# A change to a kernel

A Trainium2 kernel in Tile. Each change is traced through the code before it is run; then its result is given, and at the end why.

## The inputs

The reference program's inputs, by name, type and shape:

~~~text
x: float32 [1, 256, 64, 64]
L0_conv_Wq: float32 [256, 256]
L0_conv_Wk: float32 [256, 256]
L0_conv_Wv: float32 [256, 256]
L0_conv_Wout: float32 [256, 768]
L0_conv_bout: float32 [256]
L1_conv_w_in: float32 [256, 256]
L1_conv_b_in: float32 [256]
L1_conv_dw_w: float32 [256, 1, 3, 3]
L1_conv_dw_b: float32 [256]
L1_conv_ln_g: float32 [256]
L1_conv_ln_b: float32 [256]
L1_conv_w_off: float32 [256, 144]
L1_conv_b_off: float32 [144]
L1_conv_w_mask: float32 [256, 72]
L1_conv_b_mask: float32 [72]
L1_conv_w_out: float32 [256, 256]
L1_conv_b_out: float32 [256]
L1_conv_bn_g: float32 [256]
L1_conv_bn_b: float32 [256]
L1_conv_bn_mean: float32 [256]
L1_conv_bn_var: float32 [256]
L2_attn_wq_w: float32 [256, 256]
L2_attn_wq_b: float32 [256]
L2_attn_wk_w: float32 [256, 256]
L2_attn_wk_b: float32 [256]
L2_attn_wv_w: float32 [256, 256]
L2_attn_wv_b: float32 [256]
L2_attn_wo_w: float32 [256, 256]
L2_attn_wo_b: float32 [256]
L2_attn_wg_w: float32 [1, 1024]
L2_attn_wg_b: float32 [1]
L2_attn_kv_norm_scale: float32 [1, 8, 1, 32, 32]
L2_attn_qk_norm_scale: float32 [1, 8, 1]
L2_ffn_router_w: float32 [8, 256]
L2_ffn_w1: float32 [8, 256, 256]
L2_ffn_b1: float32 [8, 256]
L2_ffn_w2: float32 [8, 256, 256]
L2_ffn_b2: float32 [8, 256]
L3_attn_Wq: float32 [256, 256]
L3_attn_bq: float32 [256]
L3_attn_Wk: float32 [256, 256]
L3_attn_bk: float32 [256]
L3_attn_Wv: float32 [256, 256]
L3_attn_bv: float32 [256]
L3_ffn_Wg: float32 [256, 8]
L3_ffn_bg: float32 [8]
L3_ffn_W1: float32 [8, 256, 1024]
L3_ffn_b1: float32 [8, 1024]
L3_ffn_W2: float32 [8, 1024, 256]
L3_ffn_b2: float32 [8, 256]
~~~

## The kernel

This version passes the check below. Parts that the changes do not touch are left out, as marked.

~~~python
from contextlib import ExitStack
import numpy as np
import concourse.bass as bass
import concourse.tile as tile
from concourse import mybir
from concourse.ap import dram_disjoint_views
from concourse.masks import make_identity
F32 = mybir.dt.float32
BF16 = mybir.dt.bfloat16
I32 = mybir.dt.int32
AF = mybir.ActivationFunctionType
ALU = mybir.AluOpType
# ... lines 13 to 15 left out
P = 128
C = 256
HW = 64
N = HW * HW
NT = N // P
NB = 512
NBLK = N // NB
TPB = NB // P
NH = 8
D = C // NH
NE = 8
PT = 9
GP = NH * PT
PADW = HW + 2
HH = HW // 2
HROWS = HH + 2
VW = HW + 4
WINS = (64, 32, 16)
TR, TCOL = 8, 16
HC = TCOL // 2
NU = HW // HC
# ... lines 37 to 39 left out
MT = 2 * P
# ... lines 41 to 54 left out
PR = {}
# ... lines 56 to 65 left out
def bc(ap, axis, n):
    ap = ap.unsqueeze(axis)
    shape = list(ap.shape)
    shape[axis] = n
    return ap.to_broadcast(shape)
class Net:
# ... lines 72 to 75 left out
    def constants(self, pool):
# ... lines 77 to 88 left out
        nc.gpsimd.affine_select(out=self.grp, in_=self.grp, pattern=[[-8, 16], [0, 8]], base=0,
                                channel_multiplier=1, compare_op=ALU.is_ge, fill=0.0)
        nc.gpsimd.affine_select(out=self.grp, in_=self.grp, pattern=[[8, 16], [0, 8]], base=7,
# ... lines 92 to 94 left out
    def weights(self, pool, names):
        for i, name in enumerate(names):
# ... lines 97 to 101 left out
    def rows(self, pool, first, last):
        lo, hi = PR[first].start, PR[last].stop
        pr = pool.tile([P, hi - lo], F32, tag=f"pr_{first}", name="pr", bufs=1)
        self.nc.scalar.dma_start(out=pr, in_=self.A["pr"][lo:hi].partition_broadcast(P))
        for name, at in PR.items():
            if lo <= at.start and at.stop <= hi:
                self.r[name] = pr[:, at.start - lo : at.stop - lo]
    def par(self, name, i=0, n=1):
        at = PP[name].start + i
# ... lines 111 to 113 left out
    def mm(self, out, pairs):
        for i, (lhsT, rhs) in enumerate(pairs):
            self.nc.tensor.matmul(out, lhsT, rhs, start=(i == 0), stop=(i == len(pairs) - 1))
    def rstd(self, pool, var, eps, tag):
# ... lines 118 to 121 left out
        nc.vector.reciprocal(r, r)
        return r
    def group_norm(self, x, dst):
        nc, tc = self.nc, self.tc
        with tc.tile_pool(name="gn", bufs=1) as pool:
# ... lines 127 to 135 left out
            for a, b in zip(dst(0), dst(1)):
                nc.vector.tensor_scalar(*a, mean[:, 0:1], r[:, 0:1], ALU.subtract, ALU.mult)
# ... lines 138 to 153 left out
    def layer_norm(self, pool, x, out, eps, on_act=False):
        nc = self.nc
        to = lambda i: out[i] if isinstance(out, list) else out[:, i, :]
# ... lines 157 to 165 left out
        nc.vector.reciprocal(r, r)
# ... lines 167 to 169 left out
        for i in range(n):
            if on_act:
                nc.scalar.activation(to(i), x[:, i, :], AF.Identity, bias=shift[:, i : i + 1], scale=r[:, i : i + 1])
            else:
                nc.vector.tensor_scalar(to(i), x[:, i, :], mv[:, i, 0:1], r[:, i : i + 1], ALU.subtract, ALU.mult)
        return r, (shift if on_act else None)
    def to_channels(self, ps_pool, tag, src, dst, *more, on_act=False):
        nc = self.nc
        for k in range(2):
            ps = ps_pool.tile([P, NB], F32, tag=tag, name="tr_ps")
            for i in range(TPB):
                for z, a in enumerate((src,) + more):
                    nc.tensor.matmul(ps[:, i * P : (i + 1) * P], a[:, i, k * P : (k + 1) * P], self.ident, is_transpose=True,
                                     start=(i == 0 and z == 0), stop=(i == TPB - 1 and z == len(more)))
            if k == 0 or on_act:
                nc.scalar.copy(dst[:, k, :], ps)
            else:
                nc.vector.tensor_copy(dst[:, k, :], ps)
    def consts0(self, pool):
        nc = self.nc
        self.head_at = pool.tile([P, NBLK, 4 * NBLK], F32, tag="head_at", name="head_at")
        nc.gpsimd.memset(self.head_at, 0.0)
# ... lines 192 to 198 stand in the diff
        nc = self.nc
        it_i = tmp.tile([P, 1], I32, tag="it_i", name="m_it")
        nc.gpsimd.iota(it_i, pattern=[[0, 1]], base=0, channel_multiplier=1)
        h_i = tmp.tile([P, 1], I32, tag="h_i", name="m_hi")
        nc.vector.tensor_scalar(h_i, it_i, 6, 3, ALU.logical_shift_right, ALU.logical_shift_left)
        c_i = tmp.tile([P, 1], I32, tag="c_i", name="m_ci")
        nc.vector.tensor_single_scalar(c_i, it_i, HC - 1, ALU.bitwise_and)
        w_i = tmp.tile([P, 1], I32, tag="w_i", name="m_wi")
        nc.vector.tensor_tensor(w_i, c_i, h_i, ALU.bitwise_or)
        r_i = tmp.tile([P, 1], I32, tag="r_i", name="m_ri")
        nc.vector.tensor_scalar(r_i, it_i, 3, TR - 1, ALU.logical_shift_right, ALU.bitwise_and)
        t_i = tmp.tile([P, 1], I32, tag="t_i", name="m_ti")
        nc.vector.tensor_single_scalar(t_i, it_i, 3, ALU.logical_shift_right)
        q_i = tmp.tile([P, TCOL], I32, tag="q_i", name="m_qi")
        nc.gpsimd.iota(q_i, pattern=[[1, TCOL]], base=0, channel_multiplier=0)
        qf = tmp.tile([P, TCOL], F32, tag="qf", name="m_q")
        nc.vector.tensor_copy(qf, q_i)
        def ahead(k_i, n):
            kf = tmp.tile([P, 1], F32, tag="kf", name="m_k")
# ... lines 218 to 221 left out
        d_row, d_col, d_tall, d_half = ahead(r_i, TR), ahead(w_i, TCOL), ahead(t_i, TR), ahead(c_i, HC)
        def inside(out, d, at, ws):
            lo, hi = float(-(ws // 2) - at), float(ws // 2 - 1 - at)
            nc.vector.tensor_single_scalar(out, d, lo, ALU.is_ge)
            nc.vector.scalar_tensor_tensor(out, d, hi, out, ALU.is_le, ALU.mult)
        M = {}
        for ws, nr, n in ((32, 2, 10), (16, 1, 14)):
            rows = tmp.tile([P, 3, TR], F32, tag="rows", name="m_rows")
            cols = tmp.tile([P, 5, TCOL], F32, tag="cols", name="m_cols")
            for i, di in enumerate((-nr, 0, nr)):
                inside(rows[:, i], d_row, TR * di, ws)
            for j in range(5):
                inside(cols[:, j], d_col, TCOL * (1 - j % 3), ws)
            halves = cols.rearrange("p j (h c) -> p (j h) c", c=HC)
            full = pool.tile([P, 3, n, TR, HC], BF16, tag=f"mask{ws}", name=f"mask{ws}")
            for to, of, m in ((0, 0, 10),) if ws == 32 else ((2, 1, 4), (8, 1, 3), (11, 2, 3)):
                for i in range(3):
                    nc.gpsimd.tensor_tensor(full[:, i, to : to + m], bc(bc(rows[:, i], 1, m), 3, HC), bc(halves[:, of : of + m], 2, TR), ALU.mult)
            M[ws] = full.rearrange("p i j r c -> p i j (r c)")
        for to, of in ((0, 0), (6, 4)):
            nc.gpsimd.tensor_copy(M[16][:, :, to : to + 2], bc(M[32][:, 1, of : of + 2], 1, 3))
        rows = tmp.tile([P, 10, TR], F32, tag="rows10", name="m_rows")
        for i in range(10):
            inside(rows[:, i], d_tall, -TR * (i - 4), 64)
        cols = tmp.tile([P, 2, HC], F32, tag="cols2", name="m_cols")
        for s, du in enumerate((-4, 4)):
            inside(cols[:, s], d_half, HC * du, 64)
        full = pool.tile([P, 2, 10, TR, HC], BF16, tag="mask_c", name="mask_c")
        for s in range(2):
            nc.gpsimd.tensor_tensor(full[:, s], bc(rows, 3, HC), bc(bc(cols[:, s], 1, TR), 1, 10), ALU.mult)
        M["c"] = full.rearrange("p s i r c -> p s i (r c)")
        rows = tmp.tile([P, 2, TR], F32, tag="rows2", name="m_rows")
        for s, di in enumerate((-4, 4)):
            inside(rows[:, s], d_row, TR * di, 64)
        hf = tmp.tile([P, 1], F32, tag="hf", name="m_h")
        nc.vector.tensor_copy(hf, h_i)
        near = tmp.tile([P, 10], F32, tag="near", name="m_near")
        nc.vector.memset(near, 1.0)
        nc.vector.tensor_scalar(near[:, 0:2], hf.to_broadcast([P, 2]), 0.0, None, ALU.is_equal)
        nc.vector.tensor_scalar(near[:, 8:10], hf.to_broadcast([P, 2]), 0.0, None, ALU.is_gt)
        full = pool.tile([P, 2, 10, TR, HC], BF16, tag="mask_r", name="mask_r")
        for s in range(2):
            nc.gpsimd.tensor_tensor(full[:, s], bc(bc(rows[:, s], 1, 10), 3, HC), bc(bc(near, 2, TR), 3, HC), ALU.mult)
        M["r"] = full.rearrange("p s i r c -> p s i (r c)")
        return M
    def layer0(self, xc, x, xd, done):
        nc, tc = self.nc, self.tc
        mom = self.mom
        with tc.tile_pool(name="l0", bufs=1) as pool, tc.tile_pool(name="l0d", bufs=1, space=DRAM) as dpool:
            q = [pool.tile([P, N], F32, tag=f"q{hf}", name=f"l0_q{hf}") for hf in range(2)]
            k = [pool.tile([P, N], F32, tag=f"k{hf}", name=f"l0_k{hf}") for hf in range(2)]
            v = pool.tile([P, NT, P], F32, tag="v", name="l0_v")
            dram = lambda nm, shape: [dpool.tile(shape, F32, tag=f"{nm}{hf}", name=f"l0_{nm}{hf}") for hf in range(2)]
            vd, fard, neard = dram("vd", [NT, P, P]), dram("fard", [P, NBLK, NU, D]), dram("neard", [P, NBLK, 4, D])
            od = dram("od", [P, NBLK, NU, P // 2])
            recd = dpool.tile([2, 3 * D, NB], F32, tag="recd", name="l0_recd")
            with tc.tile_pool(name="l0m", bufs=1) as tmp:
                M = self.masks0(pool, tmp)
            with tc.tile_pool(name="l0y", bufs=1) as ypool:
                self.consts0(ypool)
                y = ypool.tile([P, 2, N], F32, tag="y", name="l0_y")
                tiled = lambda a: a.rearrange("p (i u r c) -> p i r u c", i=NBLK, u=NU, r=TR)
                raster = lambda a: a.rearrange("p (i r u c) -> p i r u c", i=NBLK, r=TR, u=NU)
                self.group_norm(xc, lambda m: [(tiled(y[:, m])[:, i], raster(xc[:, m])[:, i]) for i in range(NBLK)])
                done()
                with (
                    tc.tile_pool(name="l0g", bufs=1) as gpool,
                    tc.tile_pool(name="l0a", bufs=2) as wp,
# ... lines 290 to 300 stand in the diff
                tc.tile_pool(name="l0_ps", bufs=1, space=PSUM) as ps,
            ):
# ... lines 303 to 317 stand in the diff
                self.later, self.second = [], []
                with tc.manual_schedule(engines={mybir.EngineType.PE}):
                    for hf in range(2):
                        go = [None, lambda: nc.sync.dma_start(out=v, in_=vd[1].rearrange("t p c -> p t c"))][hf]
                        done = [lambda: tall(1), lambda: None][hf]
                        self.half0(hf, q[hf], k[hf], v, vt, fard[hf], neard[hf], od[hf], recd[hf], M, bd, x, xd, st, wp, ps, go, done)
                    for go in self.second:
                        go()
                    while self.later:
                        self.later.pop(0)()
# ... lines 328 to 348 stand in the diff
                for j in range(2):
                    t = nb * TPB + i + j
                    self.mm(p[:, j].rearrange("p a c -> p (a c)"),
                            [(y[:, kt, t * P : (t + 1) * P], w["w_kv0"][:, kt, cols]) for kt in range(2)])
                nc.scalar.activation(kt4[:, i : i + 2, :], p[:, :, 0, :], AF.Sigmoid)
                ps_v.append(p[:, :, 1, :].rearrange("p t (h c) -> p t h c", c=D))
                nc.scalar.activation(sq[:, i : i + 2], ps_v[-1], AF.Square)
# ... lines 356 to 381 stand in the diff
            add(ends, first(a, 0, 1), first(a, 1, 1))
            two = out[:, 1:7:5]
            add(two, first(a, 2, 1), first(a, 3, 1))
            add(ends, ends, two)
            for i in range(1, 4):
                add(out[:, i], out[:, i - 1], a[:, i + 3])
                add(out[:, 7 - i], out[:, 8 - i], a[:, 4 - i])
        add(pairs, S[:, :, 0::2], S[:, :, 1::2])
        add(near[:, :7], pairs[:, :7], pairs[:, 1:])
        add(near[:, 7], pairs[:, 7], pairs[:, 6])
        add(near[:, 1:7], near[:, 1:7], pairs[:, :6])
        nc.sync.dma_start(out=neard, in_=near)
        seven(R, S)
# ... lines 395 to 441 stand in the diff
        def states(wi, n, src):
            b = bd[wi][n % 2]
            for h in range(4):
                hp = slice(h * D, (h + 1) * D)
                nc.sync.dma_start(out=b[hp, :, hp], in_=src[hp])
            return b
        q4 = q.rearrange("p (i u n) -> p i u n", i=NBLK, u=NU)
        k4 = k.rearrange("p (i u n) -> p i u n", i=NBLK, u=NU)
        wide = lambda i, j, qs, n: (lambda hp: k[hp, (4 * i + j) * P : (4 * i + j + 1) * P], lambda hp: v[:, 4 * i + j, hp], qs, n)
        rcp = {}
        def norms(I, wis):
            for wi in wis:
                b = wp.tile([P, NB], F32, tag="rcp", name="l0_rcp")
                at = wi * D + 4 * I
                nc.sync.dma_start(out=b, in_=bc(recd[at : at + 4, :], 1, D))
                rcp.setdefault(I, {})[wi] = b
        for u in range(NU):
            s, uk = (1, u + 4) if u < 4 else (0, u - 4)
            b = states(0, u, fard[:, :, u, :])
            kt = wp.tile([P, NBLK, HB], F32, tag="kc", name="l0_kc")
            nc.sync.dma_start(out=kt, in_=k4[:, :, uk, :])
            kt = kt.rearrange("p i n -> p (i n)")
            jobs = []
            for ik in range(4):
                i0, i1 = max(0, 2 * ik - 4), min(NBLK - 1, 2 * ik + 5)
                n = i1 - i0 + 1
                piece = (lambda hp, ik=ik, kt=kt: kt[hp, ik * P : (ik + 1) * P], lambda hp, ik=ik, uk=uk: vt[:, ik, uk, hp],
                         q4[:, i0 : i1 + 1, u, :], n)
                mask = M["c"][:, s, i0 - 2 * ik + 4 : i1 - 2 * ik + 5, :]
                jobs.append(([piece], self.plain(HB, mask), [("a", HB, 0, n, i0, 1, 0, 1)]))
            def keep(accs, u=u):
                o = wp.tile([P, NBLK, HB], F32, tag="far", name="l0_o64")
                nc.scalar.copy(o.rearrange("p i n -> p (i n)"), accs["a"])
                nc.sync.dma_start(out=od[:, :, u, :], in_=o)
            self.region0({"a": (HB, [(b[:, i, :], q4[:, i, u, :], i) for i in range(NBLK)])}, jobs, wp, ps, keep, go if u == 0 else None)
        for I in range(NBLK):
            rows_of = lambda part, got={}, I=I: lambda accs: self.out_rows(hf, I, accs, got.get("o"), rcp[I], x, xd, st, wp, ps, part)
            norms(I, (0,))
            got = {}
            def cols_of(got=got, I=I):
                got["o"] = wp.tile([P, NU, HB], F32, tag="far", name="l0_far")
                nc.sync.dma_start(out=got["o"], in_=od[:, I])
            di, s = (4, 1) if I < 4 else (-4, 0)
            at = lambda j, u0, n: wide(I + di, j, q4[:, I, u0 : u0 + n, :], n)
            jobs = []
            for pieces, mask in (
                ([(3, 4, 4), (0, 0, 4)], bc(M["r"][:, s, 4, :], 1, NU)),
                ([(1, 0, 7), (0, 4, 1)], M["r"][:, s, 2:10, :]),
                ([(3, 3, 1), (2, 1, 7)], M["r"][:, s, 0:8, :]),
            ):
                jobs.append(([at(*p) for p in pieces], self.plain(HB, mask),
                             [("a", HB, z, n, u0, 1, sum(p[2] for p in pieces[:z]), 1) for z, (_, u0, n) in enumerate(pieces)]))
            self.region0({"a": (HB, [])}, jobs, wp, ps, rows_of(0, got), cols_of)
            if I == 0:
                done()
            norms(I, (1, 2))
            b = states(1, I, neard[:, I])
            jobs = []
            for di in (-2, 2, -1, 0, 1):
                if not 0 <= I + di < NBLK:
                    continue
                at = lambda j, t0, n: wide(I + di, j, q4[:, I, 2 * t0 : 2 * (t0 + n), :], 2 * n)
                edge = M[32][:, 1 + di // 2 if abs(di) == 2 else 1]
                both = M[16][:, 1 + di] if abs(di) < 2 else None
                if abs(di) == 2:
                    jobs.append(([at(0, 0, 2), at(3, 2, 2)], self.plain(P, edge[:, 2:10]), [("b", P, 0, 2, 0, 1, 0, 1), ("b", P, 1, 2, 2, 1, 2, 1)]))
                    for j in (1, 2):
                        jobs.append(([at(j, j - 1, 3)], self.plain(P, edge[:, 0:6]), [("b", P, 0, 3, j - 1, 1, 0, 1)]))
                else:
                    ends = self.halves(edge, P)[:, 0:3:2]
                    jobs.append(([at(3, 2, 2), at(0, 0, 2)],
                                 [("v", P, slice(0, 4, 3), ends, slice(0, 2)), ("v", HB, slice(1, 7), both[:, 8:14], slice(4, 10)),
                                  ("v3", P, slice(0, 4, 3), ends, slice(0, 2)),
                                  ("g2", P, slice(0, 4, 3), ends, slice(0, 2)), ("g", HB, slice(1, 7), both[:, 8:14], slice(4, 10))],
                                 [("b", P, 0, 1, 2, 1, 0, 1), ("b", P, 1, 1, 1, 1, 1, 1), ("c", HB, 0, 3, 5, 1, 4, 1), ("c", HB, 1, 3, 0, 1, 7, 1)]))
                    for j in (1, 2):
                        jobs.append(([at(j, j - 1, 3)],
                                     [("v", None, None, both[:, 0:8], slice(0, 2)), ("v3", P, slice(0, 3, 2), ends, slice(0, 4, 3)),
                                      ("g2", None, None, both[:, 0:8], slice(0, 2)), ("g3", HB, slice(1, 5), both[:, 2:6], slice(2, 6))],
# ... lines 521 to 531 left out
    def plain(self, kind, mask):
        n = mask.shape[1] * (P // 2) // kind
        mask = self.halves(mask, kind)
        return [("v", kind, slice(0, n), mask, slice(0, n)), ("g", kind, slice(0, n), mask, slice(0, n))]
    def region0(self, full, jobs, wp, ps, after, before=None):
        nc = self.nc
        HB = P // 2
        accs, seen = {}, {nm: {f[2] for f in fs} for nm, (_, fs) in full.items()}
        left = {nm: sum(o[0] == nm for job in jobs for o in job[2]) for nm in full}
        heads = [(pair, j, slice((2 * pair + j) * D, (2 * pair + j + 1) * D)) for j in range(2) for pair in range(2)]
        def first(i):
            pieces, parts, _ = jobs[i]
            n = sum(p[3] for p in pieces)
            s = {}
            for z, (key, _, qs, m) in enumerate(pieces):
                at = sum(p[3] for p in pieces[:z])
                for pair, j, hp in heads:
                    if z == 0:
                        s[pair, j] = ps.tile([P, NU, HB], F32, tag="s", name="l0_s", bufs=6)[:, :n, :]
                    nc.tensor.matmul(s[pair, j][:, at : at + m, :], key(hp), qs[hp], start=(z == 0), stop=(z == len(pieces) - 1))
# ... lines 552 to 554 left out
            to = lambda pair, j, kind, at: self.halves(sms[pair][:, j, :8] if kind is None else sms[pair][:, j], kind)[:, at]
# ... lines 556 to 572 left out
        def second(i, sms):
            pieces, _, subs = jobs[i]
# ... lines 575 to 582 left out
            for nm, wide, z, t, at, step, of, skip in subs:
                left[nm] -= 1
                to = [at + step * y for y in range(t)]
# ... lines 586 to 606 left out
    def out_rows(self, hf, I, accs, o64, rcp, x, xd, st, wp, ps, part):
# ... lines 608 to 616 left out
        cols = slice(I * NB, (I + 1) * NB)
# ... lines 618 to 626 left out
        def project(m):
            def go():
                p = ps.tile([P, NB], F32, tag="cx", name="l0_x_ps")
                self.mm(p, [(w["w_out0"][:, wi * 2 + hf, m * P : (m + 1) * P], o[:, wi, :]) for wi in range(3)])
                pv = p.rearrange("p (u r c) -> p u r c", u=NU, r=TR)
                xv = xs[:, m, :].rearrange("p (r u c) -> p u r c", r=TR, u=NU)
                nc.vector.tensor_add(xv, xv, pv)
                if hf == 1:
                    nc.vector.bn_stats(st[m][:, I, :], xs[:, m, :])
                if m == 1:
                    nc.sync.dma_start(out=xd.rearrange("m p n -> p m n")[:, :, cols], in_=xs)
# ... lines 638 to 648 left out
    def layer1(self, t, xd):
        nc, tc = self.nc, self.tc
        with tc.tile_pool(name="l1", bufs=1) as pool:
# ... lines 652 to 656 left out
            with tc.tile_pool(name="l1g", bufs=3) as gpool:
                mean, r = self.group_scale(gpool, self.mom)
                nc.vector.tensor_sub(mean, mean, self.par("bout0", 0, 2))
                for i in range(NBLK):
# ... lines 661 to 663 left out
                    for h in range(2):
                        lo, hi = max(TR * i, 0 if h == 0 else HH - 1), min(TR * i + TR, HH + 1 if h == 0 else HW)
# ... lines 666 to 672 left out
            with (
                tc.tile_pool(name="l1v", bufs=1) as vpool,
                tc.tile_pool(name="l1d", bufs=1, space=DRAM) as dpool,
# ... lines 676 to 679 left out
    def layer1_near(self, y, t, xd, pool, dpool, wp, ps):
        nc, w = self.nc, self.w
        bn_s, bn_t = self.bn(pool)
        vt = dpool.tile([VW, VW, C], F32, tag="vt", name="vt")
        zero = pool.tile([P, 2 * C], F32, tag="zero", name="zero")
        nc.gpsimd.memset(zero, 0.0)
        for at in (0, VW - 2):
# ... lines 687 to 689 left out
        def values(b):
            vs = wp.tile([P, TPB, C], F32, tag="vs", name="l1_v", bufs=2)
            for i in range(0, TPB, 2):
                p = ps.tile([P, 2, C], F32, tag="acc", name="l1_v_ps", bufs=2)
                for j in range(2):
                    r = b * TPB + i + j
                    for kt in range(2):
                        for h in range(2):
                            nc.tensor.matmul(p[h * HW : (h + 1) * HW, j, :], y[:, kt, h, r + 1, 1 : HW + 1],
                                             w["w_in1"][:, kt, :], start=(kt == 0), stop=(kt == 1))
                nc.vector.tensor_add(vs[:, i : i + 2, :], p, bc(self.row("b_in"), 1, 2))
            for h in range(2):
                r0 = HH * h + b * TPB + 2
                nc.sync.dma_start(out=vt[2 : HW + 2, r0 : r0 + TPB, :], in_=vs[h * HW : (h + 1) * HW])
# ... lines 704 to 714 left out
        with self.tc.manual_schedule(engines={mybir.EngineType.PE}):
# ... lines 716 to 752 left out
    def near_offsets(self, b, y, wp, ps):
        nc, w = self.nc, self.w
        R = TPB
# ... lines 756 to 773 left out
        def norm():
# ... lines 775 to 778 left out
            for i in range(2):
                n.append(wp.tile([P, 2, C], F32, tag="n", name="l1_n"))
# ... lines 781 to 783 left out
        def turn(i):
            fT.append(wp.tile([P, 2, 2, P], F32, tag="fT", name="fT"))
# ... lines 786 to 799 left out
    def near_weights(self, b, om, spare, wp):
        nc = self.nc
        R, K3 = TPB, 3 * NH
# ... lines 803 to 838 left out
        def rows(dy):
            ts = [term(dy - ky, ky) for ky in range(3) if 0 <= dy - ky < 3]
# ... lines 841 to 849 left out
    def near_products(self, b, xd, t, wg, vks, chunk, bn_s, bn_t, wp, ps):
        nc, w = self.nc, self.w
        R = TPB
        sx = wp.tile([P, 2, 2, R, HW], F32, tag="sx", name="l1_sx")
        held = {}
# ... lines 855 to 864 left out
        def unit(r, dy):
# ... lines 866 to 874 left out
            if dy == 4:
                pr = held["pr4"]
            else:
                pr = wp.tile([P, 5, NH, D], F32, tag="pr", name="l1_pr", bufs=3)
# ... lines 879 to 906 left out
    def layer1_any(self, xc, t):
        nc, tc, w = self.nc, self.tc, self.w
        with (
            tc.tile_pool(name="l1a", bufs=1) as pool,
            tc.tile_pool(name="l1ad", bufs=1, space=DRAM) as dpool,
        ):
# ... lines 913 to 922 left out
            ):
# ... lines 924 to 928 left out
                for i in range(NPOS // P):
                    pt = tpool.tile([P, NH, 4, D], F32, tag="pt", name="pt")
                    for dy in range(2):
                        ps = ps_t.tile([P, 2, C], F32, tag="ps", name="pt_ps")
# ... lines 933 to 938 left out
                        dst = pt[:, :, 2 * dy : 2 * dy + 2, :]
# ... lines 940 to 949 left out
    def deform(self, xc, ypad, table, pool):
# ... lines 951 to 962 left out
        base = pool.tile([P, 2, T4, GP], F32, tag="base", name="base")
# ... lines 964 to 969 left out
        with (
            tc.tile_pool(name="l1aw", bufs=1) as wp,
            tc.tile_pool(name="l1ag", bufs=2) as gpool,
            tc.tile_pool(name="l1a_ps", bufs=2, space=PSUM) as ps,
        ):
            for b in range(NBLK):
# ... lines 976 to 999 left out
                near = wp.tile([P, 2, T4, GP], I32, tag="near", name="near")
# ... lines 1001 to 1009 left out
                at = wp.tile([P, T4, GP], F32, tag="at", name="at")
# ... lines 1011 to 1024 left out
                right = wp.tile([P, T4, GP], F32, tag="right", name="right")
# ... lines 1026 to 1074 left out
    def attn2(self, t, S):
        nc, tc = self.nc, self.tc
        with tc.tile_pool(name="a2", bufs=1) as pool:
            A = {}
            A["qk"] = pool.tile([P, NT, 2 * C], F32, tag="qk", name="a2_qk")
# ... lines 1080 to 1093 left out
            ):
                self.rows(wp, "b_qkv2", "b_qkv2")
                stages = [self.attn2_project(b, t, A, wg_bd, wp, ps) for b in range(NBLK)]
                go = lambda b, *names: [stages[b][nm]() for nm in names if 0 <= b < NBLK]
# ... lines 1098 to 1125 left out
    def kv_blocks(self, pool, kv_bd, wg_bd):
# ... lines 1127 to 1135 left out
        for h in range(4):
            hp = slice(h * D, (h + 1) * D)
# ... lines 1138 to 1147 left out
    def attn2_project(self, b, t, A, wg_bd, wp, ps):
        nc, w = self.nc, self.w
        tiles = slice(b * TPB, (b + 1) * TPB)
        pairs = slice(2 * b, 2 * b + 2)
        heads = lambda x: x.rearrange("p t (h d) -> p t h d", d=D)
        of = lambda nm: A[nm].rearrange("p a s h -> p s a h")[:, pairs]
        by_tile = lambda x: x.rearrange("p (s a) h -> p s a h", a=2)
        q, k, v = A["qk"][:, tiles, 0:C], A["qk"][:, tiles, C:], A["v"][:, tiles, :]
        vT = A["vT"][:, :, b * NB : (b + 1) * NB]
        room = lambda: wp.tile([P, TPB, C], F32, tag="room", name="a2_room", bufs=3)
        held = {}
# ... lines 1159 to 1170 left out
        def lengths():
            ss = wp.tile([P, 2, TPB, NH], F32, tag="ss", name="a2_ss")
# ... lines 1173 to 1203 left out
            nc.scalar.copy(of("gate"), by_tile(g))
# ... lines 1205 to 1209 left out
    def attn2_fac(self, A):
        nc, tc = self.nc, self.tc
        NS, L = NT // 2, 2 * P
# ... lines 1213 to 1215 left out
        ):
# ... lines 1217 to 1222 left out
            rows = ps.tile([P, 2, 2, P], F32, tag="rows", name="a2_rows")
# ... lines 1224 to 1229 left out
            def carry(ends, scan, first):
                R = pool.tile([P, len(ends), NS], F32, tag="R", name="a2_R")
# ... lines 1232 to 1285 left out
    def attn2_sum(self, t, A, ked, wp, ps, route):
        nc, w = self.nc, self.w
        tri = self.triangle(wp)
        qTs, sms, before, cTs = {}, {}, {}, {}
        two = lambda u: slice(2 * u, 2 * u + 2)
        keys = lambda ti: A["qk"][:, ti, C:]
# ... lines 1292 to 1299 left out
                    nc.tensor.transpose(p[:, m, j, :], A["qk"][:, 2 * u + j, m * P : (m + 1) * P], self.ident)
            qTs[u] = wp.tile([P, 2, 2, P], F32, tag="qT", name="a2_qT")
            nc.scalar.copy(qTs[u], p)
        def scores(u):
            sms[u] = []
            for pair in range(2):
                s = ps.tile([P, 2, 2, 2, P], F32, tag="s", name="a2_s", bufs=2)
                for m in range(2):
                    for j in range(2):
                        for i in range(2):
                            hp = slice((2 * pair + i) * D, (2 * pair + i + 1) * D)
# ... lines 1311 to 1322 left out
                before[ti + 1] = wp.tile([P, 2, P], F32, tag="before", name="a2_before", bufs=4)
# ... lines 1324 to 1327 left out
        def context(u):
            c = ps.tile([P, 2, 2, P], F32, tag="c", name="a2_c_ps")
            def earlier(j, first):
                for m in range(2):
                    for h in range(4):
                        hp = slice(h * D, (h + 1) * D)
                        nc.tensor.matmul(c[hp, m, j, :], before[2 * u + j][hp, m, hp], qTs[u][hp, m, j, :], start=(first and m == 0), stop=False)
            def within(j, first):
                for m in range(2):
                    for h in range(4):
                        hp = slice(h * D, (h + 1) * D)
# ... lines 1339 to 1362 left out
        with self.tc.manual_schedule(engines={mybir.EngineType.PE}):
# ... lines 1364 to 1386 left out
    def attn2_any(self, t):
        nc, tc, w = self.nc, self.tc, self.w
        with tc.tile_pool(name="a2", bufs=1) as pool:
            ctxt = pool.tile([P, NT, C], F32, tag="ctxt", name="ctxt")
            sim = pool.tile([P, NT, NH], F32, tag="sim", name="sim")
            gate = pool.tile([P, NT, NH], F32, tag="gate", name="gate")
# ... lines 1393 to 1398 left out
            ):
                for b in range(NBLK):
                    tiles = slice(b * TPB, (b + 1) * TPB)
# ... lines 1402 to 1411 left out
    def attn2_chunks(self, t, ctxt, sim, gate):
# ... lines 1413 to 1418 left out
        ):
# ... lines 1420 to 1427 left out
            for b in range(NBLK):
                tiles = slice(b * TPB, (b + 1) * TPB)
# ... lines 1430 to 1448 left out
                ss = wp.tile([P, TPB, 2 * NH], F32, tag="ss", name="a2_ss")
# ... lines 1450 to 1472 left out
                    before = wp.tile([P, 2, P], F32, tag="before", name="a2_before")
# ... lines 1474 to 1497 left out
    def attn2_scans(self, sim, gate, fac):
# ... lines 1499 to 1502 left out
        ):
            rows = []
# ... lines 1505 to 1542 left out
        self.before = pool.tile([P, P], F32, tag="before", name="before")
# ... lines 1544 to 1557 left out
        self.base = pool.tile([P, NE], F32, tag="base", name="base")
# ... lines 1559 to 1564 left out
    def top2(self, pool, lg, hot, w, e1):
        nc = self.nc
        T = lg.shape[1]
# ... lines 1568 to 1595 left out
        tiles = slice(t0, t0 + T)
        small = lambda p: p[:, : T * NE].rearrange("p (i e) -> p i e", e=NE)
        flat = lambda a: a.rearrange("p i e -> p (i e)")
# ... lines 1599 to 1637 left out
        at = room("f_at")[:, :T]
# ... lines 1639 to 1643 left out
        nc.vector.tensor_copy(S["to"][:, :, tiles], place)
# ... lines 1645 to 1681 left out
        rows = tl([NE], "rows")
# ... lines 1683 to 1813 left out
        tiles = list(tiles)
        nc.scalar.activation(wp.tile([P, 1], F32, tag="g", name="f_gelu", bufs=1), self.one, AF.Gelu)
        ld = {i: load(i) for i in tiles[:ahead]}
        xT = turn(ld[tiles[0]][0])
        to = where(tiles[0], ld[tiles[0]][0])
# ... lines 1819 to 1868 left out
    def attn3(self, t, S):
# ... lines 1870 to 1872 left out
        with (
            tc.tile_pool(name="a3", bufs=1) as pool,
            tc.tile_pool(name="a3d", bufs=1, space=DRAM) as dpool,
        ):
# ... lines 1877 to 1899 left out
            ):
# ... lines 1901 to 1908 left out
                def add(b):
                    y = room()[:, : 2 * TPB * C].rearrange("p (r i c) -> p r i c", r=2, c=C)
                    self.outputs(b, y)
                    part = t[:, b * TPB : (b + 1) * TPB, :]
                    for r in range(2):
                        nc.vector.tensor_tensor(part, part, y[:, r], ALU.add)
# ... lines 1915 to 1980 left out
                    kt = wp.tile([P, 8, P], F32, tag="kt", name="a3_kt", bufs=4)
# ... lines 1982 to 1996 left out
                def scores(g):
# ... lines 1998 to 2001 left out
                    A = {i: kt[:, z, :] for i, z in zip(range(1, 8), (1, 3, 7, 2, 4, 5, 6))}
# ... lines 2003 to 2026 left out
                def values(g):
                    b, j = divmod(g, NPAIR)
                    if j == 0:
                        acc[b] = [ps.tile([P, 2, QB], F32, tag=f"o{z}", name=f"a3_o{z}_ps") for z in "abcd"]
                    ra, rb, rc, rd = acc[b]
                    e, et = es.pop(g)
                    for out, i, right, side in (
                        (ra[:, 0], 2, e[:, 0], 0), (ra[:, 1], 3, et[:, 2], 1), (rd[:, 0], 0, e[:, 3], 2), (rb[:, 0], 4, et[:, 0], 0),
                        (rb[:, 1], 5, et[:, 1], 1), (rc[:, 0], 6, e[:, 2], 0), (rc[:, 1], 1, et[:, 3], 1),
                    ):
                        nc.tensor.matmul(out, vs[:, j, i, :], right, start=(j == 0 and side != 1), stop=(j == NPAIR - 1 and side != 0))
                    if j == NPAIR - 1:
                        oT = oTs[b] = wp.tile([P, 2, 2, QB], F32, tag="oT", name="a3_oT", bufs=1)
                        flat = oT.rearrange("p m h n -> p (m h) n")
                        u1, u2 = small("u1"), small("u2")
                        nc.scalar.copy(u1, ra[:, 0])
                        nc.vector.tensor_tensor(u2, u1, ra[:, 1], ALU.add)
                        together(u1, u2, rd[:, 0], rb, rc, flat[:, 0], flat[:, 1:3], flat[:, 3])
# ... lines 2045 to 2197 left out
    def run(self, x, out):
        tc, nc = self.tc, self.nc
        with tc.tile_pool(name="const", bufs=1) as cpool, ExitStack() as left:
# ... lines 2201 to 2208 left out
            dpool = left.enter_context(tc.tile_pool(name="imgd", bufs=1, space=DRAM))
# ... lines 2210 to 2279 left out
    cols = lambda a: a.reshape(-1, P).T
    w_om = cat([i["L1_conv_w_off"], i["L1_conv_w_mask"]], 1)
    b_om = cat([i["L1_conv_b_off"], i["L1_conv_b_mask"]])
    at = np.arange(2 * GP).reshape(NH, PT, 2).transpose(2, 1, 0).reshape(-1)
# ... lines 2284 to 2320 left out
    pr = {
        "ln_g": i["L1_conv_ln_g"], "ln_b": i["L1_conv_ln_b"],
        "b_om": b_om, "b_omp": b_om[by_point],
        "b_qkv2": cat([i["L2_attn_wq_b"], i["L2_attn_wk_b"], i["L2_attn_wv_b"]]),
        "qk_scale": i["L2_attn_qk_norm_scale"].reshape(-1), "wg_b": i["L2_attn_wg_b"],
        "bv3": i["L3_attn_bv"], "bg3": i["L3_ffn_bg"], "b_in": i["L1_conv_b_in"], "wo_b": i["L2_attn_wo_b"],
# ... lines 2327 to 2329 left out
def kernel(**inputs):
# ... lines 2331 to 2335 left out
    A = {}
    feed = {}
    for name, a in arrays.items():
        A[name] = nc.dram_tensor(f"in_{name}", a.shape, mybir.dt.from_np(a.dtype), kind="ExternalInput").ap()
# ... lines 2340 to 2345 left out
~~~

## The check

Each version is built for the chip and then run in the instruction-level simulator with its race detector on. The run must end, and the outputs must be finite and agree with the reference within bounds. A version can fail by a data race, a semaphore race, a deadlock, NaN or inf, wrong values, a read of memory that it has not written, or a refusal by the build. The simulator fills memory that was never written with NaN and refuses most reads of bytes that still belong to an earlier tile. Tile gives a tile its slot at its first write; tiles of one tag take their slots in the order in which the code first writes them, while other ready work may be reordered; a deadlock over slots is found when the kernel is built. The race detector takes semaphore waits and drains, with what follows from them, as order. Queue order serves between TensorE's matmuls and transposes, except in the row-tile case below; on another engine it does not order a compute instruction's write after an earlier compute instruction's read, whatever the distance. It also counts as data races, when nothing orders them, two engines on one PSUM bank and 32-partition quadrant, reads included; two matmuls from different row tiles of one tiling mode into one bank and quadrant; and two Pool instructions in which different Q7 cores both read or both write the same 16 partitions, the cores being counted from each operand's start partition. A wait on an engine's compute instruction covers its earlier compute instructions. Most reads of SBUF or PSUM bytes last written under another tensor's name are refused, padding included.

## Change 1, to the kernel above

~~~diff
--- before.py
+++ after.py
@@ -192,7 +192,7 @@
         for h in range(4):
             flat = self.head_at[h * D : (h + 1) * D].rearrange("p a b -> p (a b)")
             nc.gpsimd.memset(flat[:, h : h + 36 * (NBLK - 1) + 1 : 36], 1.0)
-        self.gate = pool.tile([P, TR, HW], F32, tag="gate", name="gate")
+        self.gate = pool.tile([P, TR, HW + 1], F32, tag="gate", name="gate")
         nc.gpsimd.memset(self.gate, 1.0)
         nc.gpsimd.memset(self.gate[:, :, 0:1], 0.0)
     def masks0(self, pool, tmp):
@@ -290,11 +290,14 @@
                     tc.tile_pool(name="l0a_ps", bufs=2, space=PSUM) as ps,
                 ):
                     self.weights(ypool, ["w_qk0", "w_kv0"])
-                    for hf in range(2):
-                        S = gpool.tile([P, NBLK, NU, D], F32, tag="S", name="l0_S")
-                        self.project0(hf, y, q[hf], k[hf], None if hf else v, vd[hf], S, wp, ps)
-                        self.sums0(S, fard[hf], neard[hf], gpool)
-                        self.norms0(q[hf], k[hf], recd[hf], gpool, wp, ps)
+                    T = gpool.tile([P, HW + 1, HW + 1], F32, tag="T", name="l0_T")
+                    nc.gpsimd.memset(T[:, 0, :], 0.0)
+                    nc.gpsimd.memset(T[:, 1:, 0:1], 0.0)
+                    ET = mybir.EngineType
+                    with tc.manual_schedule(engines={ET.PE, ET.DVE, ET.Activation, ET.Pool}):
+                        for hf in range(2):
+                            S = gpool.tile([P, NBLK, NU, D], F32, tag=f"S{hf}", name="l0_S")
+                            self.prep0(hf, y, q[hf], k[hf], None if hf else v, vd[hf], S, fard[hf], neard[hf], recd[hf], T, gpool, wp, ps)
             with (
                 tc.tile_pool(name="l0o", bufs=1) as wop,
                 tc.tile_pool(name="l0w", bufs=2) as wp,
@@ -303,15 +306,14 @@
                 vt = wop.tile([P, 4, NU, P], F32, tag="vt", name="l0_vt")
                 def tall(hf):
                     by_rows = vd[hf].rearrange("(i b j) (h n) c -> b n i j h c", b=2, j=4, h=2)
-                    for b in range(2):
-                        for i in range(4):
-                            (nc.sync, nc.scalar)[b].dma_start(
-                                out=vt[b * HW : (b + 1) * HW, i].rearrange("p (j h) c -> p j h c", h=2), in_=by_rows[b][:, i])
+                    for u in (4, 5, 6, 7, 0, 1, 2, 3):
+                        for b in range(2):
+                            (nc.sync, nc.scalar)[b].dma_start(out=vt[b * HW : (b + 1) * HW, :, u], in_=by_rows[b][:, :, u // 2, u % 2])
                 tall(0)
                 self.weights(wop, ["w_out0"])
                 bd = [[wp.tile([P, (NU, 4)[wi], P], F32, tag=f"bd{wi}{i}", name=f"l0_bd{wi}", bufs=1) for i in range(2)] for wi in range(2)]
                 for b in bd[0] + bd[1]:
-                    nc.gpsimd.memset(b, 0.0)
+                    (nc.vector if b is bd[0][0] else nc.gpsimd).memset(b, 0.0)
                 self.zero = wop.tile([P, CX], I32, tag="zero", name="zero")
                 nc.gpsimd.memset(self.zero, 0)
                 st = [pool.tile([P, NBLK, 6], F32, tag=f"st{m}", name="l0_st") for m in range(2)]
@@ -328,21 +330,32 @@
                 for m in range(2):
                     nc.vector.bn_aggr(mom[:, m, :], st[m])
                     nc.vector.tensor_add(mom[:, m, 0:1], mom[:, m, 0:1], self.par("bout0", m))
-    def project0(self, hf, y, q, k, v, vd, S, wp, ps):
+    def prep0(self, hf, y, q, k, v, vd, S, fard, neard, recd, T, pool, wp, ps):
         nc, w = self.nc, self.w
-        for dst, base in ((k, C), (q, 0)):
+        blk = lambda nb: slice(nb * NB, (nb + 1) * NB)
+        def channels(dst, nb, base, also=None):
+            p = ps.tile([P, NB], F32, tag="qk", name="l0_qk_ps", bufs=3)
             cols = slice(base + hf * P, base + hf * P + P)
-            for nb in range(NBLK):
-                p = ps.tile([P, NB], F32, tag="qk", name="l0_qk_ps", bufs=3)
-                self.mm(p, [(w["w_qk0"][:, kt, cols], y[:, kt, nb * NB : (nb + 1) * NB]) for kt in range(2)])
-                nc.scalar.activation(dst[:, nb * NB : (nb + 1) * NB], p, AF.Sigmoid)
-        cols = slice(hf * 2 * P, (hf + 1) * 2 * P)
-        for nb in range(NBLK):
-            ts = slice(nb * TPB, (nb + 1) * TPB)
-            vb = wp.tile([P, TPB, P], F32, tag="vb", name="l0_vb") if v is None else v[:, ts, :]
+            self.mm(p, [(w["w_qk0"][:, kt, cols], y[:, kt, blk(nb)]) for kt in range(2)])
+            if also is not None:
+                nc.scalar.activation(also, p.rearrange("p (u r c) -> p r u c", u=NU, r=TR), AF.Sigmoid)
+            nc.scalar.activation(dst[:, blk(nb)], p, AF.Sigmoid)
+        q5 = q.rearrange("p (i u r c) -> p i r u c", i=NBLK, u=NU, r=TR)
+        rows = T[:, 1:].rearrange("p (i r) x -> p i r x", r=TR)
+        add = lambda o, a: nc.vector.tensor_tensor(o, o, a, ALU.add)
+        for i in range(NBLK):
+            channels(k, i, C, rows[:, i, :, 1:].rearrange("p r (u c) -> p r u c", c=HC))
+            at = rows[:, i].rearrange("p r x -> p (r x)")
+            nc.vector.tensor_tensor_scan(at, self.gate.rearrange("p r x -> p (r x)"), at, 0.0, ALU.mult, ALU.add)
+        for r in range(1, TR):
+            add(rows[:, :, r], rows[:, :, r - 1])
+        for i in range(1, NBLK):
+            add(rows[:, i], bc(rows[:, i - 1, TR - 1], 1, TR))
+        def keys(nb):
             kt4 = wp.tile([P, TPB, P], F32, tag="kt", name="l0_kt")
             ss = wp.tile([P, TPB, 4], F32, tag="ss", name="l0_ss")
             sq = wp.tile([P, TPB, 4, D], F32, tag="sq", name="l0_sq")
+            cols = slice(hf * 2 * P, (hf + 1) * 2 * P)
             ps_v = []
             for i in range(0, TPB, 2):
                 p = ps.tile([P, 2, 2, P], F32, tag="kv", name="l0_kv_ps", bufs=4)
@@ -356,26 +369,72 @@
             nc.vector.tensor_reduce(ss, sq, AX.X, ALU.add)
             nc.vector.tensor_scalar_max(ss, ss, 1e-24)
             nc.scalar.activation(ss, ss, AF.Sqrt)
+            return kt4, ss, ps_v
+        def values(nb, kt4, ss, ps_v):
+            ts = slice(nb * TPB, (nb + 1) * TPB)
+            vb = wp.tile([P, TPB, P], F32, tag="vb", name="l0_vb") if v is None else v[:, ts, :]
             nc.vector.reciprocal(ss, ss)
             for i, p in zip(range(0, TPB, 2), ps_v):
                 vs = vb[:, i : i + 2, :].rearrange("p t (h c) -> p t h c", c=D)
                 nc.vector.tensor_mul(vs, p, bc(ss[:, i : i + 2], 3, D))
             nc.sync.dma_start(out=vd[ts].rearrange("t p c -> p t c"), in_=vb)
-            sums = [ps.tile([P, TPB, P], F32, tag="qk", name="l0_S_ps", bufs=3) for _ in range(2)]
+            return kt4, vb
+        def tiles(nb, kt4, vb):
+            sums = [ps.tile([P, TPB, D], F32, tag="qk", name="l0_S_ps", bufs=3) for _ in range(2)]
             for i in range(TPB):
-                for b, p in enumerate(sums):
-                    half = slice(b * HW, (b + 1) * HW)
-                    self.mm(p[:, i, :], [(kt4[half, i, :], vb[half, i, :])])
+                for h in range(4):
+                    for b, p in enumerate(sums):
+                        half, hp = slice(b * HW, (b + 1) * HW), slice(h * D, (h + 1) * D)
+                        self.mm(p[hp, i, :], [(kt4[half, i, hp], vb[half, i, hp])])
             for b, p in enumerate(sums):
-                for h in range(4):
-                    hp = slice(h * D, (h + 1) * D)
-                    nc.scalar.copy(S[hp, nb, b::2, :], p[hp, :, hp])
+                nc.scalar.copy(S[:, nb, b::2, :], p)
+        def weighed(i):
+            prs = []
+            wide = lambda a: a.rearrange("p r (u c) -> p r u c", c=HC)
+            for ws in WINS:
+                half, ni = ws // 2, ws // 2 // TR
+                d = T[:, TR * (i + ni) : TR * (i + ni + 1)] if i + ni < NBLK else bc(T[:, HW], 1, TR)
+                if i >= ni:
+                    hi, d = d, wp.tile([P, TR, HW + 1], F32, tag="d", name="l0_d")
+                    (nc.vector if ws == 16 else nc.gpsimd).tensor_tensor(d, hi, T[:, TR * (i - ni) : TR * (i - ni + 1)], ALU.subtract)
+                e = wp.tile([P, TR, HW - HC], F32, tag="e", name="l0_e")[:, :, : HW - half]
+                mid = HW - 2 * half
+                if mid > 0:
+                    nc.vector.tensor_tensor(e[:, :, :mid], d[:, :, 2 * half : HW], d[:, :, :mid], ALU.subtract)
+                nc.vector.tensor_tensor(e[:, :, mid:], bc(d[:, :, HW], 2, half), d[:, :, mid : mid + half], ALU.subtract)
+                pr = wp.tile([P, NU, TR, HC], F32, tag="prq", name="l0_prq", bufs=3)
+                to = pr.rearrange("p u r c -> p r u c")
+                nc.vector.tensor_tensor(to[:, :, :ni], wide(d[:, :, half : 2 * half]), q5[:, i, :, :ni], ALU.mult)
+                nc.vector.tensor_tensor(to[:, :, ni:], wide(e), q5[:, i, :, ni:], ALU.mult)
+                prs.append(pr.rearrange("p u r c -> p (u r c)"))
+            return prs
+        nrm = ps.tile([P, NB], F32, tag="nrm", name="l0_nrm_ps", bufs=1)
+        def norms(i, prs):
+            for wi, pr in enumerate(prs):
+                nc.tensor.matmul(nrm[wi * D : (wi + 1) * D, :], self.head_at[:, i, :], pr, start=(i == 0), stop=(i == NBLK - 1))
+        behind = []
+        channels(q, 0, 0)
+        for nb in range(NBLK):
+            if nb + 1 < NBLK:
+                channels(q, nb + 1, 0)
+            got = keys(nb)
+            for go in behind:
+                go()
+            prs = weighed(nb)
+            vals = values(nb, *got)
+            behind = [lambda nb=nb, vals=vals: tiles(nb, *vals), lambda nb=nb, prs=prs: norms(nb, prs)]
+        for go in behind:
+            go()
+        rec = pool.tile([3 * D, NB], F32, tag="rec", name="l0_rec")
+        nc.vector.tensor_scalar_add(rec, nrm[: 3 * D], 1e-6)
+        nc.vector.reciprocal(rec, rec)
+        nc.sync.dma_start(out=recd, in_=rec)
+        self.sums0(S, fard, neard, pool)
     def sums0(self, S, fard, neard, pool):
         nc = self.nc
         add = lambda o, a, b: nc.gpsimd.tensor_tensor(o, a, b, ALU.add)
-        pairs = pool.tile([P, NBLK, 4, D], F32, tag="pairs", name="l0_pairs")
-        near = pool.tile([P, NBLK, 4, D], F32, tag="near", name="l0_near")
         R = pool.tile([P, NBLK, NU, D], F32, tag="R", name="l0_R")
+        pairs, near = R[:, :, :4], R[:, :, 4:]
         def seven(out, a):
             first = lambda x, i, z: x[:, i : i + 5 : 4] if z else x[:, i]
             ends = out[:, 0:8:7]
@@ -395,47 +454,6 @@
         cols = lambda x: x.rearrange("p i u e -> p u i e")
         seven(cols(S), cols(R))
         nc.sync.dma_start(out=fard, in_=S)
-    def norms0(self, q, k, recd, pool, wp, ps):
-        nc = self.nc
-        T = pool.tile([P, HW + 1, HW], F32, tag="T", name="l0_T")
-        nc.gpsimd.memset(T[:, 0, :], 0.0)
-        k5 = k.rearrange("p (i u r c) -> p i r u c", i=NBLK, u=NU, r=TR)
-        flat = lambda a: a.rearrange("p r x -> p (r x)")
-        rows = T[:, 1:].rearrange("p (i r) x -> p i r x", r=TR)
-        for i in range(NBLK):
-            nc.scalar.copy(rows[:, i].rearrange("p r (u c) -> p r u c", c=HC), k5[:, i])
-            nc.vector.tensor_tensor_scan(flat(rows[:, i]), flat(self.gate), flat(rows[:, i]), 0.0, ALU.mult, ALU.add)
-        add = lambda o, a: nc.vector.tensor_tensor(o, o, a, ALU.add)
-        for r in range(1, TR):
-            add(rows[:, :, r], rows[:, :, r - 1])
-        for i in range(1, NBLK):
-            add(rows[:, i], bc(rows[:, i - 1, TR - 1], 1, TR))
-        p = ps.tile([P, NB], F32, tag="nrm", name="l0_nrm_ps", bufs=1)
-        for i in range(NBLK):
-            prs = []
-            for ws in WINS:
-                half, ni = ws // 2, ws // 2 // TR
-                a, b = half + 1, HW - half + 1
-                d = T[:, TR * (i + ni) : TR * (i + ni + 1)] if i + ni < NBLK else bc(T[:, HW], 1, TR)
-                if i >= ni:
-                    hi, d = d, wp.tile([P, TR, HW], F32, tag="d", name="l0_d", bufs=1)
-                    nc.vector.tensor_tensor(d, hi, T[:, TR * (i - ni) : TR * (i - ni + 1)], ALU.subtract)
-                e = wp.tile([P, TR, HW], F32, tag="e", name="l0_e")
-                nc.scalar.copy(e[:, :, :a], d[:, :, half - 1 : half - 1 + a])
-                if b > a:
-                    nc.vector.tensor_tensor(e[:, :, a:b], d[:, :, a + half - 1 : b + half - 1], d[:, :, a - half - 1 : b - half - 1], ALU.subtract)
-                at = max(a, b)
-                nc.vector.tensor_tensor(e[:, :, at:], bc(d[:, :, HW - 1], 2, HW - at), d[:, :, at - half - 1 : HW - half - 1], ALU.subtract)
-                pr = wp.tile([P, NU, TR, HC], F32, tag="prq", name="l0_prq", bufs=3)
-                nc.vector.tensor_tensor(pr.rearrange("p u r c -> p r u c"), e.rearrange("p r (u c) -> p r u c", c=HC),
-                                        q[:, i * NB : (i + 1) * NB].rearrange("p (u r c) -> p r u c", u=NU, r=TR), ALU.mult)
-                prs.append(pr.rearrange("p u r c -> p (u r c)"))
-            for wi, pr in enumerate(prs):
-                nc.tensor.matmul(p[wi * D : (wi + 1) * D, :], self.head_at[:, i, :], pr, start=(i == 0), stop=(i == NBLK - 1))
-        rec = pool.tile([3 * D, NB], F32, tag="rec", name="l0_rec")
-        nc.vector.tensor_scalar_add(rec, p[: 3 * D], 1e-6)
-        nc.vector.reciprocal(rec, rec)
-        nc.sync.dma_start(out=recd, in_=rec)
     def half0(self, hf, q, k, v, vt, fard, neard, od, recd, M, bd, x, xd, st, wp, ps, go, done):
         nc, w = self.nc, self.w
         HB = P // 2
~~~

### Trace

1. The hunks, in order.
 - `consts0`: `gate` goes from [P,8,64] to [P,8,65].
 - `layer0`: one `T` [P,65,65] in `gpool`, zeroed by Pool in row 0 and column 0; tags `S0` and `S1`; `manual_schedule` over PE, DVE, Activation and Pool; one call of `prep0`.
 - `tall`: `vt` is loaded by u, not by i, in 16 DMAs; one `bd` memset moves to VectorE.
 - `prep0` merges `project0` and `norms0`: PSUM tags `qk` (3), `kv` (4), `nrm` (1); SBUF tags `kt`, `ss`, `sq`, `vb`, `d`, `e`, `prq`.
 - `sums0`: `pairs` and `near` become halves of `R`.
 - `norms0` is removed.

2. `gate` and the scan. `rows[:, i]` flattens to 8·65 = 520 contiguous elements, and so does `gate`. At x=0 the gate is 0 and the data is the zeroed column, so the state restarts at 0; at x=1 it takes the first key. Does `T[:, 1:, 0:1]` survive into hf=1? ACT writes only `rows[:, i, :, 1:]`, and the scan and row adds leave 0 in column 0. Row 0 is outside `rows`. So T[r][x] is the sum over rows < r and columns < x, and every byte of it is written under the name T before it is read.

3. Window arithmetic in `weighed`. For image row y = 8i+r, the high side is row y+half of T and the low side y−half.
 - i=0, ws=64: ni=4, high T[32:40], no subtraction.
 - i=3: high T[56:64].
 - i=4: 4+4=8, so `bc(T[:, HW], 1, TR)` minus T[0:8].
 - i=7, ws=16: high is row 64, low T[48:56].
 
 All rows lie in 0..64.
 Columns with x<half use d[half:2·half], which is ni groups of 8.
 - ws=64: mid=0, so e[0:32] = d[64]−d[0:32].
 - ws=32: mid=32, e[0:32] = d[32:64]−d[0:32], e[32:48] = d[64]−d[32:48].
 - ws=16: mid=48, e[0:48] = d[16:64]−d[0:48], e[48:56] = d[64]−d[48:56].
 
 The `e` tile has 56 columns, which the largest case fills. `wide(e)` gives 8−ni groups, matching `to[:, :, ni:]`. The old window is reproduced, apart from rounding.

4. PSUM space: 3+4+1 = 8 banks, the whole of PSUM. Do the forced orders make a cycle on `qk`? In iteration 1 the order is q2, S0a, S0b; in iteration 2, q3 takes q2's bank, already read by ACT in code order. `sums[0]` is first written before `sums[1]`, in order of creation. At the end come tiles(7) and norms(7); then hf=1 starts with k blocks whose banks ACT has drained. No cycle.

5. `kv`, `kt`, `vb`, `prq`. keys(2) takes the two `kv` banks of keys(0); their last reader, values(0), stands earlier. keys(2) also takes the `kt` slot of block 0; tiles(0) ran as `behind` in iteration 1. values(2) takes `vb` slot 0 after tiles(0) as well. weighed(nb) needs all three `prq` slots, read by norms(nb−1), which `behind` issues just before it. Every waiter follows its producer in code order.

6. ACT and DVE across each other. `activation(ss, ss, AF.Sqrt)` waits on the reduction, which precedes weighed(nb) on DVE. tiles(nb−1) on PE waits on values(nb−1), already earlier on DVE. Pool's `d` waits for DVE reads two `d` tiles back; in `weighed`, DVE waits on Pool only for the current `d`. `nrm` of hf=1 waits for the DVE read in `tensor_scalar_add(rec, ...)`, which is earlier. No deadlock.

7. New matmul shape: `kt4[half, i, hp]` has K=64 and M=32; output `p[hp, i, :]` has 32 partitions and 32 columns. Row starts 0/64 and column starts 0/32/64/96 match the Trainium skill's TensorE tile positions. Do two row tiles meet in one bank? b=0 always writes `sums[0]` and b=1 `sums[1]`, separate banks. A bank's later reuse passes through the ACT copy. Each product has start=True; the Trainium skill's PSUM page says this clears bits, not data, and no group stays open in those banks, so earlier columns survive. `nc.scalar.copy(S[:, nb, b::2, :], p)` reads only columns that four i and four h have written.

8. `nrm`: three outputs in quadrants 0, 1, 2 of one bank, each with its own start at i=0. Full-height K=128 gives one row tile. The reader takes 96 partitions, all written. Rows 96 to 127 are never read.

9. Engine collisions on `kv`: ACT reads p for Sigmoid and Square; DVE reads it in `tensor_mul` only after the reciprocal of `ss`, which follows Sqrt, after all those ACT reads. Ordered. On `qk`, both sigmoids are on ACT. Pool touches only T and `d`, never PSUM.

10. `sums0`: near lies in R[:, :, 4:], and `seven(R, S)` overwrites it after `dma_start(out=neard, in_=near)`. Is that a write under a running read? Both are accesses to tile R, and Tile makes the Pool write wait for the DMA. `pairs` has its last read before `seven`. The second `seven` reads R only after R is rewritten whole. hf=1 uses `S1`, so its copies do not touch S0 under the `fard` DMA.

11. `tall`: `by_rows[b][:, :, u // 2, u % 2]` is [64, 4, 128] and the target `vt[64 rows, :, u]` the same, with u = 2j+h as before. The eight u for both b cover all of `vt`; partitions stay in dim 0. The timing of `tall(1)` does not change. VectorE may memset an SBUF tile, and the state DMA follows by tracking.

12. Space at the peak, in bytes per partition, counting visible tiles:
 - l0: q and k 65536, v 16384, masks 14336, st 384: 96640.
 - l0y: y 32768, head_at 1024, gate 2080, and two weights of 4096 if stored as [2,512] fp32: 44064.
 - l0g: S0+S1 16384, T 16900 (16928 rounded), R 8192, rec 2048: 43552.
 - l0a: kt 4096, ss 128, sq 4096, vb 4096, d 4160, e 3584, prq 6144: 26304.
 
 The sum is 210560, against about 212,800 (about 208 KiB), leaving about 2,250. The former version by the same sum is 208640, so growth is 1920. Does the constants pool fit in about 2,250? `ident` and `grp` look like 512 each; parameter columns and other constants stand in lines left out, as does whether `done()` frees xc. The visible part fits, but the margin is unproved.

13. Weighing. Values, slot order, banks and row tiles all close. The riskiest new access is the bank shared by products of different halves; `self.mm(p[hp, i, :], [(kt4[half, i, hp], vb[half, i, hp])])` closes it, since p goes with b. The remaining risk is a refusal for space, with about 2.2 KB for unseen constants; no printed line shows an overflow. The forecast is that the version passes.

Verdict before the run: it passes the check (chance of passing: 73 in 100).

### Result

The version passed the check.

## Why change 1 passed

A near version deadlocked:

~~~text
DeadlockException: Deadlock detected!
Tile l0_e_429 (needed by I-430, InstTensorTensor from kernel.py::402) is waiting for a slot of tag 'e' of pool 'l0a' (bufs=2); all of that tag's slots are held by l0_e_424, l0_e_426.
If the tiles on a line above must be live at the same time, raise bufs= for their tag or give some of them another tag.
  line 2364, in kernel: with tile.TileContext(nc) as tc:
~~~

From that version to this one:

~~~diff
--- before.py
+++ after.py
@@ -389,6 +389,7 @@
             for b, p in enumerate(sums):
                 nc.scalar.copy(S[:, nb, b::2, :], p)
-        def boxes(i):
-            found = []
+        def weighed(i):
+            prs = []
+            wide = lambda a: a.rearrange("p r (u c) -> p r u c", c=HC)
             for ws in WINS:
                 half, ni = ws // 2, ws // 2 // TR
@@ -402,14 +403,8 @@
                     nc.vector.tensor_tensor(e[:, :, :mid], d[:, :, 2 * half : HW], d[:, :, :mid], ALU.subtract)
                 nc.vector.tensor_tensor(e[:, :, mid:], bc(d[:, :, HW], 2, half), d[:, :, mid : mid + half], ALU.subtract)
-                found.append((ni, d[:, :, half : 2 * half], e))
-            return found
-        def weighed(i, found):
-            prs = []
-            wide = lambda a: a.rearrange("p r (u c) -> p r u c", c=HC)
-            for ni, left, right in found:
                 pr = wp.tile([P, NU, TR, HC], F32, tag="prq", name="l0_prq", bufs=3)
                 to = pr.rearrange("p u r c -> p r u c")
-                nc.vector.tensor_tensor(to[:, :, :ni], wide(left), q5[:, i, :, :ni], ALU.mult)
-                nc.vector.tensor_tensor(to[:, :, ni:], wide(right), q5[:, i, :, ni:], ALU.mult)
+                nc.vector.tensor_tensor(to[:, :, :ni], wide(d[:, :, half : 2 * half]), q5[:, i, :, :ni], ALU.mult)
+                nc.vector.tensor_tensor(to[:, :, ni:], wide(e), q5[:, i, :, ni:], ALU.mult)
                 prs.append(pr.rearrange("p u r c -> p (u r c)"))
             return prs
@@ -419,11 +414,12 @@
                 nc.tensor.matmul(nrm[wi * D : (wi + 1) * D, :], self.head_at[:, i, :], pr, start=(i == 0), stop=(i == NBLK - 1))
         behind = []
+        channels(q, 0, 0)
         for nb in range(NBLK):
-            channels(q, nb, 0)
+            if nb + 1 < NBLK:
+                channels(q, nb + 1, 0)
             got = keys(nb)
-            found = boxes(nb)
             for go in behind:
                 go()
-            prs = weighed(nb, found)
+            prs = weighed(nb)
             vals = values(nb, *got)
             behind = [lambda nb=nb, vals=vals: tiles(nb, *vals), lambda nb=nb, prs=prs: norms(nb, prs)]
~~~

The easiest place to break is the order of slot use inside `weighed`. The tags `e` and `d` of `l0a` have two slots each, while `for ws in WINS` makes three `e` tiles per block.

In the passing version each `e` is written and read for the last time in one trip, by `nc.vector.tensor_tensor(to[:, :, ni:], wide(e), q5[:, i, :, ni:], ALU.mult)`. The third tile therefore waits only for a read that stands earlier on the same engine.

The near version's `boxes` wrote all three and kept them by `found.append((ni, d[:, :, half : 2 * half], e))`; their readers stood in `weighed`, called later. With VectorE's order fixed by `manual_schedule`, the third first-write waited for reads behind it.

The message gives this: `l0_e_429` waits while `l0_e_424` and `l0_e_426` hold both slots. The ids fit the first block: one write for ws=64, two for ws=32, then I-430, likely the `e[:, :, :mid]` write for ws=16.

From block 4 on, `boxes` would also have held three `d` tiles (not run). `prq` really does keep three tiles, and has `bufs=3`, freed by `norms` in `behind` before `weighed`.

The rule comes from the message and Tile's slot order. Nothing of the near version reached a chip.

The trace in hindsight. Steps 5 and 6 decided it, by finding each slot's last reader earlier in the forced order, but incompletely: step 5 went through `kv`, `kt`, `vb` and `prq` and left out `e`, the tag that the near run shows to be critical; of `e` and `d`, step 6 treated only `d`.

Step 9 is false in "Pool touches only T and `d`": `sums0`, called from `prep0`, also runs Pool adds on S and R. "never PSUM" still holds.

Step 12's sums recount: 210560 used, about 2,250 left, growth 1920. Its constants were a guess from left-out lines; the pass settles that the build found space. Step 13 named the row tiles as the riskiest access; that reasoning holds, but slot order for `e` was the closer danger.

To carry over. When a loop is moved into a forced engine order, count for every tag the tiles first written before the first one's last reader, and compare with `bufs`; splitting a make-and-use loop into two passes raises that count.
